# Window and global attention block with layer norm and gated channel mixing

A Trainium2 kernel in raw Bass, and a series of changes to it. Each change is traced through the code, then its result is given.

The kernel handles 16 chunks of 512 tokens, each cut into four windows of 128. After a set-up over the four batches, `walk` runs one `step` per window on every engine: chunks 0 to 2 plainly, ten chunks in a loop of two chunks per trip, then the rest plus two draining chunks. A step works on several windows at once: the current one, `t` one window back, `o` two, `l` three and `f` seven. The tensor engine fills the PSUM buffers `S`, `T`, `V`, `A`, `B` and `C`, the scalar and vector engines empty them, GpSimd works in SBUF, and the sync engine moves the split q and k through DRAM into the two `stack` buffers. Nothing but semaphores orders the engines, and `Chunk.count` turns a chunk and a window into the number of increments to await.

## The inputs

The reference program's inputs, by name, type and shape:

~~~text
L0_attn_x: float32 [4, 2048, 256]
L0_attn_wq: float32 [256, 256]
L0_attn_bq: float32 [256]
L0_attn_wk: float32 [256, 256]
L0_attn_bk: float32 [256]
L0_attn_wv: float32 [256, 256]
L0_attn_bv: float32 [256]
L0_attn_wo: float32 [256, 256]
L0_attn_bo: float32 [256]
L0_ffn_W_r: float32 [256, 256]
L0_ffn_W_k: float32 [256, 256]
L0_ffn_W_v: float32 [256, 256]
L0_ffn_mu_r: float32 [256]
L0_ffn_mu_k: float32 [256]
~~~

## The kernel

This version passes the check below. Parts that the changes do not touch are left out, as marked.

~~~python
import concourse.bass as bass
from concourse import mybir
from contextlib import ExitStack
BATCH, SEQ, HID, HEADS = 4, 2048, 256, 16
HEAD = HID // HEADS
WIN = 128
GLOB = 64
GAP = SEQ // GLOB
GPW = WIN // GAP
CW = 4
CT = CW * WIN
CHUNKS = BATCH * SEQ // CT
CPB = SEQ // CT
KC = HID // 128
GH = 4
NG = HEADS // GH
VW = HEAD + 1
NV = HEADS * VW
COR = NV + HEADS
QPART = [0, 0, 0, 1, 1, 2]
KPART = [0, 1, 2, 0, 1, 0]
NPROD = len(QPART)
SROWS = NPROD * HEAD
SCALE = HEAD ** -0.5
EPS = 1e-5
class Chunk:
    def __init__(self, i, c):
        self.i, self.c = i, c
        self.p = c % 2
    def shift(self, d):
        return Chunk(self.i, self.c + d)
    def exists(self):
        return self.i is not None or 0 <= self.c < CHUNKS
    def is_first(self):
        return self.i is None and self.c == 0
    def number(self):
        return self.c if self.i is None else self.i * 2 + self.c
    def count(self, per_chunk, more):
        if self.i is None:
            return self.c * per_chunk + more
        assert self.c * per_chunk + more > 0
        return self.i * (2 * per_chunk) + (self.c * per_chunk + more)
    def half_count(self, per_chunk):
        if self.i is None:
            return (self.c // 2 + 1) * per_chunk
        return self.i * per_chunk + (self.c // 2 + 1) * per_chunk
def back(ch, w, d):
    q, r = divmod(w - d, CW)
    return ch.shift(q), r
def upto(eng, sem, value):
    if isinstance(value, int) and value <= 0:
        return
    eng.wait_ge(sem, value)
LOOP_FROM, LOOP_TIMES, LAST = 3, 5, CHUNKS + 2
def walk(eng, step):
    for c in range(LOOP_FROM):
        for w in range(CW):
            step(Chunk(None, c), w)
    with eng.Fori(0, LOOP_TIMES) as i:
        for c in range(LOOP_FROM, LOOP_FROM + 2):
            for w in range(CW):
                step(Chunk(i, c), w)
    for c in range(LOOP_FROM + 2 * LOOP_TIMES, LAST):
        for w in range(CW):
            step(Chunk(None, c), w)
def build(nc, x, xT, xgT, wq, wk, wv, wo, wr, wk2, wv2, bqk, bv, bo, mu_rk, out):
    f32, bf16 = mybir.dt.float32, mybir.dt.bfloat16
    ALU, ACT, AX = mybir.AluOpType, mybir.ActivationFunctionType, mybir.AxisListType
# ... lines 69 to 72 left out
    parts_dram = nc.dram_tensor("parts_dram", (2, 2, KC, 3, 128, CT), bf16, kind="Internal").ap()
    cor_dram = nc.dram_tensor("cor_dram", (BATCH * GLOB, COR), f32, kind="Internal").ap()
    vsum_dram = nc.dram_tensor("vsum_dram", (CHUNKS, NV), f32, kind="Internal").ap()
# ... lines 76 to 78 left out
    with ctx:
        def sb(name, shape, dt=f32):
            return ctx.enter_context(nc.sbuf_tensor(name, shape, dt))
        def pb(name, shape):
            return ctx.enter_context(nc.psum_tensor(name, shape, f32))
        def sem(name):
            return ctx.enter_context(nc.semaphore(name))
        W = {k: sb("w_" + k, [128, KC, HID]) for k in ("q", "k", "v", "o", "r", "k2", "v2")}
        W_DRAM = dict(q=wq, k=wk, v=wv, o=wo, r=wr, k2=wk2, v2=wv2)
# ... lines 88 to 164 left out
        S = pb("S", [128, 2, 512])
        T = pb("T", [128, 2, 512])
        V = pb("V", [128, 512])
        A = pb("A", [128, 512])
        B = pb("B", [128, 512])
        C = pb("C", [128, 512])
# ... lines 171 to 190 left out
        g_exp = sem("g_exp")
        g_cor = sem("g_cor")
        g_tr = sem("g_tr")
        g_cT = sem("g_cT")
        g_num = sem("g_num")
        g_row = sem("g_row")
        g_stored = [sem(f"g_stored{p}") for p in range(2)]
        x_summed = sem("x_summed")
        vs_proj = sem("vs_proj")
        vs_done = sem("vs_done")
        qk_mm = sem("qk_mm")
        v_mm = sem("v_mm")
        s_mm = sem("s_mm")
# ... lines 204 to 248 left out
            def __init__(self, eng, semaphore):
                self.eng, self.sem, self.n = eng, semaphore, 0
            def link(self, ins):
                self.n += 1
                ins.then_inc(self.sem, 1)
            def after(self):
                self.eng.wait_ge(self.sem, self.n)
            def restart(self):
                if self.n:
                    self.after()
                    self.eng.sem_clear(self.sem)
                    self.n = 0
        N_FIRST, N_REST = 6, 6
        block = ctx.enter_context(nc.Block())
        @block.sync
        def _(sp):
# ... lines 265 to 269 left out
            def load_xT(ch):
                if not ch.exists():
                    return
                upto(sp, v_mm, ch.count(CW, -CW))
                sp.dma_start(xT_sb[:, ch.p, :, :], xT_v[bass.ds(ch.number(), 1)].rearrange("o p k t -> p (o k) t")
                             ).then_inc(xT_in[ch.p], 16)
            def load_tokens(ch):
                if not ch.exists():
                    return
                upto(sp, other_done, ch.count(CW, -CW))
                n = bass.ds(ch.number(), 1)
                sp.dma_start(cor[0:WIN:GAP, ch.p, :, :], cor_v[n].rearrange("o r w f -> r (o w) f")
                             ).then_inc(cor_in[ch.p], 16)
                sp.dma_start(vsum[:, ch.p, :], vsum_dram[n].rearrange("o f -> (o f)").partition_broadcast(128)
                             ).then_inc(cor_in[ch.p], 16)
            def load_x(ch, half):
                upto(sp, x_bo_done, ch.count(CW, -CW + 2 * (half + 1)))
                sp.dma_start(x_sb[:, 2 * half:2 * half + 2, :],
                             x_tok[bass.ds(ch.number(), 1)].rearrange("o p w f -> p (o w) f")[:, 2 * half:2 * half + 2, :]
                             ).then_inc(x_in[half], 16)
            load_xT(Chunk(None, 0))
            for k in range(2):
                sp.dma_start(sum_in[k], xT_b[0, :, k, :]).then_inc(sum_loaded[k], 16)
            for k in ("o", "r", "k2", "v2"):
                sp.dma_start(W[k][:, :, :], W_DRAM[k].rearrange("(k p) n -> p k n", p=128)).then_inc(w_in, 16)
            sp.dma_start(mu[:, :, :], mu_rk).then_inc(w_in, 16)
            sp.dma_start(bo_row[:, :], bo.partition_broadcast(128)).then_inc(w_in, 16)
            def now(value):
                return value if isinstance(value, int) else sp.snap(sp.to_reg(value))
            def restack(m, un):
                kind, g = un % 2, un // 2
                if un == 0:
                    read_at = now(m.count(CW * NG, -CW * NG))
                split_at = now(m.count(4, un + 1))
                stored_at = now(m.count(4 * 16, 16 * (un + 1)))
                if un == 0:
                    upto(sp, t_mm, read_at)
                sp.wait_ge(parts_done, split_at)
                sp.dma_start(parts_dram[m.p, kind, g].rearrange("s p t -> p s t"), parts[:, un % 2, :, :]
                             ).then_inc(parts_out, 16)
                sp.wait_ge(parts_out, stored_at)
                for pr, s in enumerate(KPART if kind else QPART):
                    sp.dma_start(stack[m.p][kind][HEAD * pr:HEAD * (pr + 1), 8 * g:8 * g + 8, :],
                                 parts_dram[m.p, kind, g, s].rearrange("(h d) t -> d h t", d=HEAD)
                                 ).then_inc(stack_in[m.p], 16)
            for un in range(4):
                restack(Chunk(None, 0), un)
            for b in range(BATCH):
                if b + 1 < BATCH:
                    for k in range(KC):
                        sp.wait_ge(x_summed, KC * b + k + 1)
                        sp.dma_start(sum_in[k], xT_b[b + 1, :, k, :]).then_inc(sum_loaded[k], 16)
                sp.wait_ge(g_row, b + 1)
                sp.dma_start(cor_dram[b * GLOB:(b + 1) * GLOB, :], g_out[:, b % 2, :]).then_inc(g_stored[b % 2], 16)
            sp.wait_ge(vs_done, 1)
            for c in range(CPB):
                sp.dma_start(vsum_v[c], vs_sb[:, :]).then_inc(scratch_out, 16)
            for p in range(2):
                sp.wait_ge(g_stored[p], 16 * BATCH // 2)
            sp.wait_ge(scratch_out, 16 * CPB)
            load_tokens(Chunk(None, 0))
            load_xT(Chunk(None, 1))
            def step(ch, w):
                nxt = ch.shift(1)
                if w == 0:
                    load_xT(ch.shift(2))
                if w % 2 == 0 and ch.exists():
                    load_x(ch, w // 2)
                if w == 2:
                    load_tokens(nxt)
                if w < 2 and nxt.exists():
                    restack(nxt, 2 * w)
                    restack(nxt, 2 * w + 1)
                f, fw = back(ch, w, 7)
                if f.exists():
                    sp.wait_ge(o_done, f.count(CW, fw + 1))
                    n = bass.ds(f.number(), 1)
                    sp.dma_start(out_tok[n].rearrange("o p w f -> p (o w) f")[:, fw, :], o_sb[:, fw % 2, :]
                                 ).then_inc(y_out[fw % 2], 16)
            walk(sp, step)
            for p in range(2):
                sp.wait_ge(y_out[p], 16 * CHUNKS * CW // 2)
        @block.tensor
        def _(pe):
            mm, tr = nc.tensor.matmul, nc.tensor.transpose
            def project(dst, lhs, rhs):
                for kc in range(KC):
                    last = mm(dst, lhs(kc), rhs(kc), start=(kc == 0), stop=(kc == KC - 1))
                return last
# ... lines 359 to 363 left out
            def unit(m, un):
                kind, g = un % 2, un // 2
                if un == 0:
                    pe.wait_ge(xT_in[m.p], m.half_count(16))
                    upto(pe, va_done, m.count(CW, 0))
                else:
                    pe.wait_ge(rest_done, m.count(4, un))
                project(A[:, :], lambda kc: W["qk"[kind]][:, kc, 128 * g:128 * g + 128],
                        lambda kc: xT_sb[:, m.p, kc, :]).then_inc(qk_mm, 1)
            def v_unit(m, w):
                project(A[:, 0:HID], lambda kc: xT_sb[:, m.p, kc, WIN * w:WIN * (w + 1)],
                        lambda kc: W["v"][:, kc, :]).then_inc(v_mm, 1)
# ... lines 376 to 413 left out
            def scores(ch, w, g):
                if w == 0 and g == 0:
                    pe.wait_ge(stack_in[ch.p], ch.half_count(16 * 4 * NPROD))
                upto(pe, smax_done, ch.count(CW * NG, NG * w + g - 1))
                q, k = stack[ch.p]
                tok = slice(WIN * w, WIN * (w + 1))
                for j in range(GH):
                    h = GH * g + j
                    last = mm(S[:, g % 2, WIN * j:WIN * (j + 1)], q[0:SROWS, h, tok], k[0:SROWS, h, tok],
                              start=True, stop=True)
                last.then_inc(s_mm, 1)
            def scores_T(ch, w, g):
                if g == 0:
                    pe.wait_ge(mT_sb, ch.count(CW, w + 1))
                upto(pe, exp_done, ch.count(CW * NG, NG * w + g - 1))
                q, k = stack[ch.p]
                tok = slice(WIN * w, WIN * (w + 1))
                for j in range(GH):
                    h = GH * g + j
                    dst = T[:, g % 2, WIN * j:WIN * (j + 1)]
                    mm(dst, k[0:SROWS, h, tok], q[0:SROWS, h, tok], start=True, stop=False)
                    last = mm(dst, sel[:, h:h + 1].broadcast_to([3 * HEADS, WIN]), mT[:, w % 2, :], start=False, stop=True)
                last.then_inc(t_mm, 1)
            def times_v(ch, w, g):
                pe.wait_ge(exp_done, ch.count(CW * NG, NG * w + g + 1))
                if g == 0:
                    upto(pe, av_sb, ch.count(CW, w))
                for j in range(GH):
                    h = GH * g + j
                    last = mm(V[32 * j:32 * (j + 1), WIN * g:WIN * (g + 1)], va_all[:, ch.p, w, VW * h:VW * h + 32],
                              pT[:, w % 2, h, :], start=True, stop=True)
                if g == NG - 1:
                    last.then_inc(pv_mm, 1)
            def step(ch, w):
                nxt, prev = ch.shift(1), ch.shift(-1)
                s, t = ch.exists(), back(ch, w, 1)
                o, l = back(ch, w, 2), back(ch, w, 3)
                f = back(ch, w, 7)
                f_before = back(ch, w, 8)
                if s:
                    scores(ch, w, 0)
                    scores(ch, w, 1)
                if l[0].exists():
                    pe.wait_ge(x1_done, l[0].count(CW, l[1] + 1))
                    for kc in range(KC):
                        last = tr(B[:, 128 * kc:128 * (kc + 1)],
                                  x1[:, 4 * l[0].p + l[1], 128 * kc:128 * (kc + 1)], ident[:, :])
                    last.then_inc(x1T_mm, 1)
                if nxt.exists():
                    if w < 2:
                        unit(nxt, 2 * w)
                    elif w == 2:
                        pe.wait_ge(rest_done, nxt.count(4, 4))
                        v_unit(nxt, 0)
                if w == 3 and prev.exists():
                    pe.wait_ge(relu_done, prev.count(KC, 1))
                    project(A[:, :], lambda kc: W["k2"][:, kc, 128:256], lambda kc: xk[:, kc, :]).then_inc(k2_mm, 1)
                if t[0].exists():
                    if f_before[0].exists():
                        pe.wait_ge(v2_used, f_before[0].count(CW, f_before[1] + 1))
                    else:
                        upto(pe, vwin_sb, t[0].count(CW, t[1]))
                    pe.wait_ge(m_parts_done, t[0].count(CW, t[1] + 1))
                    tr(C[:, 0:64].bitcast(bf16), m_parts[:, t[1] % 2, :, :].rearrange("p s h -> p (s h)"),
                       ident_h[:, :]).then_inc(mT_mm, 1)
                if o[0].exists():
                    upto(pe, x1T_sb, o[0].count(CW, o[1]))
                    pe.wait_ge(av_sb, o[0].count(CW, o[1] + 1))
                    for g in range(NG):
                        last = tr(B[:, 128 * g:128 * (g + 1)], av[:, o[1] % 2, WIN * g:WIN * (g + 1)], ident[:, :])
                    last.then_inc(avT_mm, 1)
                if s:
                    scores(ch, w, 2)
                    scores(ch, w, 3)
                if t[0].exists():
                    scores_T(*t, 0)
                    scores_T(*t, 1)
                    mm(C[:, 0:NV], ones[:, :], va[:, t[0].p, t[1], :, 0:VW], start=True, stop=True
                       ).then_inc(vwin_mm, 1)
                if nxt.exists():
# ... lines 494 to 504 left out
                if o[0].exists():
                    pe.wait_ge(att_done, o[0].count(CW, o[1] + 1))
                    for kc in range(KC):
                        last = tr(B[:, 128 * kc:128 * (kc + 1)], att[:, o[1] % 2, 128 * kc:128 * (kc + 1)],
                                  ident[:, :])
                    last.then_inc(attT_mm, 1)
                if t[0].exists():
                    scores_T(*t, 2)
                    times_v(*t, 0)
                if o[0].exists():
                    pe.wait_ge(attT_sb, o[0].count(CW, o[1] + 1))
                    project(B[:, 0:HID], lambda kc: attT[:, o[1] % 2, kc, :], lambda kc: W["o"][:, kc, :]
                            ).then_inc(wo_mm, 1)
                if t[0].exists():
                    scores_T(*t, 3)
                    times_v(*t, 1)
                if f[0].exists():
                    if t[0].exists():
                        pe.wait_ge(vwin_sb, t[0].count(CW, t[1] + 1))
                    else:
                        pe.wait_ge(v2_used, f_before[0].count(CW, f_before[1] + 1))
                    pe.wait_ge(mix_done, f[0].count(2, 2))
                    project(C[:, 0:HID], lambda kc: xr[:, kc, WIN * f[1]:WIN * (f[1] + 1)],
                            lambda kc: W["r"][:, kc, :]).then_inc(r_mm, 1)
                if t[0].exists():
                    times_v(*t, 2)
                    times_v(*t, 3)
                if nxt.exists() and w == 3:
                    pe.wait_ge(va_done, nxt.count(CW, 3))
                    v_unit(nxt, 3)
                if w == 2 and prev.exists():
                    if nxt.exists():
                        pe.wait_ge(va_done, nxt.count(CW, 2))
                    else:
                        pe.wait_ge(relu_done, prev.count(KC, 0))
                    pe.wait_ge(mix_done, prev.count(2, 1))
                    project(A[:, :], lambda kc: W["k2"][:, kc, 0:128], lambda kc: xk[:, kc, :]).then_inc(k2_mm, 1)
                if f[0].exists():
                    pe.wait_ge(th_done, f[0].count(CW, f[1] + 1))
                    pe.wait_ge(kact_done, f[0].count(KC, KC))
                    project(C[:, 0:HID], lambda kc: kact[:, kc, WIN * f[1]:WIN * (f[1] + 1)],
                            lambda kc: W["v2"][:, kc, :]).then_inc(v2_mm, 1)
            pe.wait_ge(const_done, 2)
            pe.wait_ge(w_in, 16 * N_REST)
            walk(pe, step)
        @block.scalar
        def _(act):
            fn = nc.scalar.activation
            act.wait_ge(xg_in, 16 * N_FIRST)
            banks = [S[:, 0], S[:, 1], T[:, 0], T[:, 1]]
            for n in range(4):
                kind, g = n // 2, n % 2
                act.wait_ge(g_proj, n + 1)
                fn((gk if kind else gq)[:, g, :], banks[n][:, 0:HID], ACT.Identity,
                   bias=b_col[:, kind, g:g + 1]).then_inc(g_qk, 1)
            def first_part(m, un):
                kind, g = un % 2, un // 2
                act.wait_ge(qk_mm, m.count(4, un + 1))
                upto(act, parts_out, m.count(64, 16 * (un - 1)))
                fn(parts[:, un % 2, 0, :], A[:, :], ACT.Identity, bias=b_col[:, kind, g:g + 1]).then_inc(part1, 1)
            for un in range(4):
                first_part(Chunk(None, 0), un)
            def sum_x(b):
                for kc in range(KC):
                    act.wait_ge(sum_loaded[kc], 16 * (b + 1))
                    fn(sum_in[kc], sum_in[kc], ACT.Identity,
                       accum_out=xsum[:, kc, b:b + 1]).then_inc(x_summed, 1)
            for b in range(BATCH):
                act.wait_ge(g_arg, b + 1)
                fn(gs2[b % 2], gs2[b % 2], ACT.Exp, scale=SCALE)
                fn(gs1[b % 2], gs1[b % 2], ACT.Exp, scale=SCALE).then_inc(g_exp, 1)
                sum_x(b)
                act.wait_ge(g_tr, b + 1)
                fn(gcT[b % 2], T[0:GLOB, :, :].rearrange("p a t -> p (a t)"), ACT.Copy).then_inc(g_cT, 1)
            def step(ch, w):
                nxt, prev = ch.shift(1), ch.shift(-1)
                s, t = ch.exists(), back(ch, w, 1)
                o, l = back(ch, w, 2), back(ch, w, 3)
                f = back(ch, w, 7)
                if l[0].exists():
                    act.wait_ge(x1T_mm, l[0].count(CW, l[1] + 1))
                    if l[1] == 0:
                        upto(act, mix_done, l[0].count(2, -2))
                    fn(x1T[:, l[0].p, :, 1 + WIN * l[1]:1 + WIN * (l[1] + 1)],
                       B[:, 0:HID].rearrange("p (k t) -> p k t", k=KC), ACT.Copy).then_inc(x1T_sb, 1)
                if nxt.exists() and w < 2:
                    first_part(nxt, 2 * w)
                if w == 3 and prev.exists():
                    act.wait_ge(k2_mm, prev.count(KC, 2))
                    fn(kact[:, 1, :], A[:, :], ACT.Relu).then_inc(relu_done, 1)
                if t[0].exists():
                    act.wait_ge(mT_mm, t[0].count(CW, t[1] + 1))
                    fn(mT[:, t[1] % 2, :], C[0:3 * HEADS, 0:64].bitcast(bf16), ACT.Copy).then_inc(mT_sb, 1)
                def exps(g):
                    act.wait_ge(t_mm, t[0].count(CW * NG, NG * t[1] + g + 1))
                    if g == 0:
                        upto(act, pv_mm, t[0].count(CW, t[1] - 1))
                    fn(pT[:, t[1] % 2, GH * g:GH * (g + 1), :], T[:, g % 2, :].rearrange("p (h q) -> p h q", h=GH),
                       ACT.Exp, scale=SCALE).then_inc(exp_done, 1)
                if t[0].exists():
                    exps(0)
                    exps(1)
                    act.wait_ge(vwin_mm, t[0].count(CW, t[1] + 1))
                    upto(act, other_done, t[0].count(CW, t[1] - 1))
                    fn(vwin[:, t[1] % 2, :], C[:, 0:NV], ACT.Copy).then_inc(vwin_sb, 1)
                if nxt.exists() and w < 2:
                    first_part(nxt, 2 * w + 1)
                if o[0].exists():
                    act.wait_ge(attT_mm, o[0].count(CW, o[1] + 1))
                    fn(attT[:, o[1] % 2, :, :], B[:, 0:HID].rearrange("p (k t) -> p k t", k=KC), ACT.Copy
                       ).then_inc(attT_sb, 1)
                if t[0].exists():
                    exps(2)
                    exps(3)
                if f[0].exists():
                    act.wait_ge(r_mm, f[0].count(CW, f[1] + 1))
                    upto(act, v2_used, f[0].count(CW, f[1] - 1))
                    fn(th[:, f[1] % 2, :], C[:, 0:HID], ACT.Tanh, scale=0.5).then_inc(th_done, 1)
                if t[0].exists():
                    act.wait_ge(pv_mm, t[0].count(CW, t[1] + 1))
                    upto(act, avT_mm, t[0].count(CW, t[1] - 1))
                    fn(av[:, t[1] % 2, :], V[:, :], ACT.Copy).then_inc(av_sb, 1)
                if s:
                    act.wait_ge(m_diff_done, ch.count(CW, w + 1))
                    upto(act, other_done, ch.count(CW, w - 1))
                    fn(e_zero[:, w % 2, :], negm[:, w % 2, :], ACT.Exp, scale=SCALE)
                    fn(e_cor[:, w % 2, :], m_diff[:, w % 2, :], ACT.Exp, scale=SCALE).then_inc(e_done, 1)
                if w == 2 and prev.exists():
                    act.wait_ge(k2_mm, prev.count(KC, 1))
                    upto(act, v2_mm, prev.count(CW, 0))
                    fn(kact[:, 0, :], A[:, :], ACT.Relu).then_inc(relu_done, 1)
            walk(act, step)
        @block.vector
        def _(dve):
            v = nc.vector
            chain = Chain(dve, dve_seq)
            v.memset(va_all[:, :, :, :], 1.0).then_inc(dve_const, 1)
            v.memset(cor[:, :, :, :], 0.0).then_inc(dve_const, 1)
            v.memset(gv[:, :, :, :], 1.0).then_inc(dve_const, 1)
            v.memset(vs_sb[:, :], float(SEQ)).then_inc(dve_const, 1)
            v.memset(keep[:, :], 1.0).then_inc(dve_const, 1)
            dve.wait_ge(dve_const, 5)
            v.memset(keep[:, 0:CHUNKS:CPB], 0.0).then_inc(dve_const, 1)
            dve.wait_ge(dve_const, 6)
            dve.wait_ge(const_done, 1)
# ... lines 650 to 653 left out
            def rest_of(m, un):
                kind, g = un % 2, un // 2
                dve.wait_ge(part1, m.count(4, un + 1))
                upto(dve, parts_done, m.count(4, un - 1))
                v.scalar_tensor_tensor(rest[:, un % 2, :], A[:, :], b_col[:, kind, g:g + 1], parts[:, un % 2, 0, :],
                                       ALU.add, ALU.subtract).then_inc(rest_done, 1)
            def v_out(m, w):
                dve.wait_ge(v_mm, m.count(CW, w + 1))
                upto(dve, pv_mm, m.count(CW, -2 * CW + w + 1))
                upto(dve, vwin_mm, m.count(CW, -2 * CW + w + 1))
                v.tensor_tensor(va[:, m.p, w, :, 0:HEAD], A[:, 0:HID].rearrange("p (h d) -> p h d", h=HEADS),
                                bv_row[:, :].rearrange("p (h d) -> p h d", h=HEADS), ALU.add).then_inc(va_done, 1)
# ... lines 666 to 668 left out
                v_out(Chunk(None, 0), w)
            for b in range(BATCH):
                p = b % 2
                row = g_out[:, p, NV:COR]
                dve.wait_ge(g_score, b + 1)
                if b >= 2:
                    dve.wait_ge(g_stored[p], 16 * (b // 2))
                sc = S[0:GLOB, :, :].rearrange("p a (h t) -> p (a h) t", t=GLOB)
                s2 = gs2[p].rearrange("p (h t) -> p h t", t=GLOB)
                s1 = gs1[p].rearrange("p (h t) -> p h t", t=GLOB)
                blk = same[:, :].unsqueeze(1).broadcast_to([GLOB, HEADS, GLOB])
                chain.link(v.scalar_tensor_tensor(s2, blk, 1.0, sc, ALU.add, ALU.mult))
                chain.link(v.tensor_tensor(s1, blk, sc, ALU.mult))
# ... lines 682 to 690 left out
                v.tensor_tensor(gv[:, p, :, 0:HEAD], V[0:GLOB, 0:HID].rearrange("p (h d) -> p h d", h=HEADS),
                                bv_row[0:GLOB, :].rearrange("p (h d) -> p h d", h=HEADS), ALU.add).then_inc(g_v, 1)
                dve.wait_ge(g_exp, b + 1)
                v.tensor_tensor(gc[p], gs2[p], gs1[p], ALU.subtract).then_inc(g_cor, 1)
                dve.wait_ge(g_num, b + 1)
                v.tensor_copy(g_out[:, p, 0:NV], B[0:GLOB, 0:NV]).then_inc(g_row, 1)
            dve.wait_ge(vs_proj, 1)
            v.scalar_tensor_tensor(vs_sb[:, :].rearrange("p (h d) -> p h d", h=HEADS)[:, :, 0:HEAD],
# ... lines 699 to 702 left out
            v.tensor_scalar(one_mu[:, :, :], mu[:, :, :], -1.0, 1.0, ALU.mult, ALU.add).then_inc(one_mu_done, 1)
            def step(ch, w):
                if w == 0:
                    chain.restart()
                nxt, prev = ch.shift(1), ch.shift(-1)
                s = ch.exists()
                o, l = back(ch, w, 2), back(ch, w, 3)
                f = back(ch, w, 7)
                wp, op, fp = w % 2, o[1] % 2, f[1] % 2
                def maximum(g):
                    dve.wait_ge(s_mm, ch.count(CW * NG, NG * w + g + 1))
                    v.tensor_reduce(smax[:, wp, GH * g:GH * (g + 1)],
                                    S[:, g % 2, :].rearrange("p (h k) -> p h k", h=GH), AX.X, ALU.max,
                                    negate=True).then_inc(smax_done, 1)
                if w == 3 and prev.exists():
                    upto(dve, r_mm, prev.count(CW, 0))
                    for kc in range(KC):
                        dve.wait_ge(mix_a_done, prev.count(2 * KC, KC + kc + 1))
                        last = v.scalar_tensor_tensor(xr[:, kc, :], x1T[:, prev.p, kc, 1:CT + 1],
                                                      mu[:, 0, kc:kc + 1], mix_a[:, kc, :], ALU.mult, ALU.add)
                    last.then_inc(mix_done, 1)
                if s:
                    maximum(0)
                    maximum(1)
                if nxt.exists():
                    if w < 2:
                        rest_of(nxt, 2 * w)
                    elif w == 2:
                        v_out(nxt, 0)
                if o[0].exists():
                    dve.wait_ge(avT_mm, o[0].count(CW, o[1] + 1))
                    dve.wait_ge(other_done, o[0].count(CW, o[1] + 1))
                    chain.link(v.tensor_tensor(num[:, op, :, :],
                                               B[:, :].rearrange("p (h d) -> p h d", h=HEADS)[:, :, 0:VW],
                                               other[:, op, :].rearrange("p (h d) -> p h d", h=HEADS), ALU.add))
                    chain.after()
                    chain.link(v.reciprocal(rden[:, op, :], num[:, op, :, HEAD]))
                    chain.after()
                    v.tensor_tensor(att[:, op, :].rearrange("p (h d) -> p h d", h=HEADS), num[:, op, :, 0:HEAD],
                                    rden[:, op, :].unsqueeze(2).broadcast_to([128, HEADS, HEAD]), ALU.mult
                                    ).then_inc(att_done, 1)
                if s:
                    maximum(2)
                    maximum(3)
                    if w == 0:
                        dve.wait_ge(cor_in[ch.p], ch.half_count(32))
                    dve.wait_ge(smax_done, ch.count(CW * NG, NG * (w + 1)))
                    upto(dve, e_done, ch.count(CW, w - 1))
                    upto(dve, m_parts_done, ch.count(CW, w - 1))
                    v.tensor_tensor(negm[:, wp, :], smax[:, wp, :], cor[:, ch.p, w, NV:COR], ALU.min
                                    ).then_inc(negm_done, 1)
                if nxt.exists():
                    if w < 2:
                        rest_of(nxt, 2 * w + 1)
                    elif w == 2:
                        v_out(nxt, 1)
                    else:
                        v_out(nxt, 2)
                if o[0].exists():
                    dve.wait_ge(wo_mm, o[0].count(CW, o[1] + 1))
                    dve.wait_ge(x_bo_done, o[0].count(CW, o[1] + 1))
                    chain.link(v.tensor_tensor(y[:, op, :], B[:, 0:HID], x_bo[:, op, :], ALU.add))
# ... lines 765 to 770 left out
                if o[0].exists():
                    dve.wait_ge(rs1_done, o[0].count(CW, o[1] + 1))
                    v.tensor_scalar(x1[:, 4 * o[0].p + o[1], :], y[:, op, :], mv1[:, op, 0:1], rs1[:, op, :],
                                    ALU.subtract, ALU.mult).then_inc(x1_done, 1)
                if w == 2 and prev.exists():
                    dve.wait_ge(x1T_sb, prev.count(CW, CW))
                    if not prev.is_first():
                        n = prev.number()
# ... lines 779 to 806 left out
        def _(pool):
# ... lines 808 to 832 left out
            g_.memset(ones[:, :], 1.0).then_inc(const_done, 1)
            pool.wait_ge(const_done, 2)
            def split(m, un):
                chain.link(g_.tensor_copy(parts[:, un % 2, 1, :], rest[:, un % 2, :]))
                chain.after()
                g_.tensor_tensor(parts[:, un % 2, 2, :], rest[:, un % 2, :], parts[:, un % 2, 1, :], ALU.subtract
                                 ).then_inc(parts_done, 1)
            for un in range(4):
                pool.wait_ge(rest_done, un + 1)
                split(Chunk(None, 0), un)
            pool.wait_ge(w_in, 16 * N_REST)
            pool.wait_ge(one_mu_done, 1)
            def rstd(ve, rs, mv, done):
                chain.link(g_.tensor_tensor(ve, mv, eps[:, :], ALU.add))
                chain.after()
                g_.tensor_tensor(rs, ve, minus_half[:, :], ALU.pow).then_inc(done, 1)
            def step(ch, w):
                if w == 0:
                    chain.restart()
                nxt, prev = ch.shift(1), ch.shift(-1)
                s, t = ch.exists(), back(ch, w, 1)
                o, l = back(ch, w, 2), back(ch, w, 3)
                f = back(ch, w, 7)
                wp, tp, op, fp = w % 2, t[1] % 2, o[1] % 2, f[1] % 2
                if nxt.exists() and w < 2:
                    pool.wait_ge(rest_done, nxt.count(4, 2 * w + 1))
                if w == 3 and prev.exists():
                    pool.wait_ge(relu_done, prev.count(KC, 2))
                    g_.tensor_tensor(kact[:, 1, :], kact[:, 1, :], kact[:, 1, :], ALU.mult
                                     ).then_inc(kact_done, 1)
                if o[0].exists():
                    if o[1] % 2 == 0:
                        pool.wait_ge(x_in[o[1] // 2], o[0].count(16, 16))
                    upto(pool, mv1_done, o[0].count(CW, o[1] - 1))
                    g_.tensor_tensor(x_bo[:, op, :], x_sb[:, o[1], :], bo_row[:, :], ALU.add
# ... lines 868 to 870 left out
                if s:
                    pool.wait_ge(negm_done, ch.count(CW, w + 1))
                    upto(pool, e_done, ch.count(CW, w - 1))
                    upto(pool, mT_mm, ch.count(CW, w - 1))
# ... lines 875 to 881 left out
                    chain.after()
                    g_.tensor_tensor(m_parts[:, wp, 2, :], m_rest[:, wp, :], m_parts[:, wp, 1, :], ALU.subtract
                                     ).then_inc(m_parts_done, 1)
                if t[0].exists():
                    pool.wait_ge(vwin_sb, t[0].count(CW, t[1] + 1))
                    pool.wait_ge(e_done, t[0].count(CW, t[1] + 1))
                    if nxt.exists() and w < 2:
                        pool.wait_ge(rest_done, nxt.count(4, 2 * w + 2))
                    if t[1] == 0:
                        pool.wait_ge(cor_in[t[0].p], t[0].half_count(32))
                    h3 = "p (h d) -> p h d"
                    ez = e_zero[:, tp, :].unsqueeze(2).broadcast_to([128, HEADS, VW])
                    ec = e_cor[:, tp, :].unsqueeze(2).broadcast_to([128, HEADS, VW])
                    chain.link(g_.tensor_tensor(t_rest[:, :], vsum[:, t[0].p, :], vwin[:, tp, :], ALU.subtract))
# ... lines 896 to 900 left out
                    chain.link(g_.tensor_tensor(t_rest[:, :].rearrange(h3, h=HEADS),
                                                t_rest[:, :].rearrange(h3, h=HEADS), ez, ALU.mult))
                    chain.after()
                    upto(pool, att_done, t[0].count(CW, t[1] - 1))
                    g_.tensor_tensor(other[:, tp, :], t_rest[:, :], t_cor[:, :], ALU.add).then_inc(other_done, 1)
                elif nxt.exists() and w < 2:
                    pool.wait_ge(rest_done, nxt.count(4, 2 * w + 2))
                    split(nxt, 2 * w + 1)
                if o[0].exists():
                    pool.wait_ge(mv1_done, o[0].count(CW, o[1] + 1))
                    rstd(ve1[:, op, :], rs1[:, op, :], mv1[:, op, 1:2], rs1_done)
                if w == 2 and prev.exists():
                    pool.wait_ge(halo_done, prev.count(1, 1))
                    for which in (1, 0):
                        for kc in range(KC):
                            if which == 0:
                                pool.wait_ge(mix_done, prev.count(2, 1))
                            g_.tensor_tensor(mix_a[:, kc, :], x1T[:, prev.p, kc, 0:CT],
                                             one_mu[:, which, kc:kc + 1].broadcast_to([128, CT]), ALU.mult
                                             ).then_inc(mix_a_done, 1)
                    pool.wait_ge(relu_done, prev.count(KC, 1))
                    g_.tensor_tensor(kact[:, 0, :], kact[:, 0, :], kact[:, 0, :], ALU.mult
                                     ).then_inc(kact_done, 1)
                if f[0].exists():
                    pool.wait_ge(mv2_done, f[0].count(CW, f[1] + 1))
                    rstd(ve2[:, fp, :], rs2[:, fp, :], mv2[:, fp, 1:2], rs2_done)
            walk(pool, step)
def kernel(L0_attn_x, L0_attn_wq, L0_attn_bq, L0_attn_wk, L0_attn_bk, L0_attn_wv, L0_attn_bv, L0_attn_wo, L0_attn_bo,
# ... lines 929 to 944 left out
    aps = {k: nc.dram_tensor(k, a.shape, mb.dt.from_np(a.dtype), kind="ExternalInput").ap() for k, a in arrays.items()}
    out = nc.dram_tensor("out", (BATCH * SEQ, HID), mb.dt.float32, kind="ExternalOutput").ap()
# ... lines 947 to 950 left out
~~~

## The check

Each version is built for the chip and then run in the instruction-level simulator with its race detector on. The run must end, and the outputs must be finite and agree with the reference within bounds. A version can fail by a data race (a PSUM bank conflict among them), a semaphore race, a deadlock, NaN or inf, wrong values, a read of memory that it has not written, or a refusal by the build. The simulator fills memory that was never written with NaN and refuses most reads of bytes that still belong to an earlier tile.

## Change 1, to the kernel above

~~~diff
--- before.py
+++ after.py
@@ -476,15 +476,15 @@
                     pe.wait_ge(m_parts_done, t[0].count(CW, t[1] + 1))
                     tr(C[:, 0:64].bitcast(bf16), m_parts[:, t[1] % 2, :, :].rearrange("p s h -> p (s h)"),
                        ident_h[:, :]).then_inc(mT_mm, 1)
+                if s:
+                    scores(ch, w, 2)
+                    scores(ch, w, 3)
                 if o[0].exists():
                     upto(pe, x1T_sb, o[0].count(CW, o[1]))
                     pe.wait_ge(av_sb, o[0].count(CW, o[1] + 1))
                     for g in range(NG):
                         last = tr(B[:, 128 * g:128 * (g + 1)], av[:, o[1] % 2, WIN * g:WIN * (g + 1)], ident[:, :])
                     last.then_inc(avT_mm, 1)
-                if s:
-                    scores(ch, w, 2)
-                    scores(ch, w, 3)
                 if t[0].exists():
                     scores_T(*t, 0)
                     scores_T(*t, 1)
@@ -510,14 +510,7 @@
                     last.then_inc(attT_mm, 1)
                 if t[0].exists():
                     scores_T(*t, 2)
-                    times_v(*t, 0)
-                if o[0].exists():
-                    pe.wait_ge(attT_sb, o[0].count(CW, o[1] + 1))
-                    project(B[:, 0:HID], lambda kc: attT[:, o[1] % 2, kc, :], lambda kc: W["o"][:, kc, :]
-                            ).then_inc(wo_mm, 1)
-                if t[0].exists():
                     scores_T(*t, 3)
-                    times_v(*t, 1)
                 if f[0].exists():
                     if t[0].exists():
                         pe.wait_ge(vwin_sb, t[0].count(CW, t[1] + 1))
~~~

The change moves `scores` 2 and 3 ahead of the `av` transposes, and takes `times_v` 0 and 1 and the `W["o"]` projection into `B` out of the tensor engine's step. Two things are to be checked: whether every column of `V` that the `av` copy reads is written for its window, and whether `wo_mm` reaches each count that the vector engine awaits.

`times_v` with group `g` writes `V[32 * j:32 * (j + 1), WIN * g:WIN * (g + 1)]`, so its four calls cover 128 columns each on all 128 partitions. The diff deletes the calls for groups 0 and 1, columns 0 to 255. Groups 2 and 3 remain, and group 3 still raises `pv_mm`. The scalar engine therefore passes `act.wait_ge(pv_mm, t[0].count(CW, t[1] + 1))` in step (0, 1) and runs `fn(av[:, t[1] % 2, :], V[:, :], ACT.Copy)` over all 512 columns. Set-up reads `V[0:GLOB, 0:HID]`, which is 64 partitions; on partitions 64 to 127 the printed lines write no product into the columns 0 to 255. The copy reads memory that was never written.

`wo_mm` was raised by the deleted projection with `W["o"]`. The vector engine's `dve.wait_ge(wo_mm, o[0].count(CW, o[1] + 1))` first asks for 1 in step (0, 2), where `o` is window 0, and would stay parked there. That is a second fault, but the copy of `V` for window 0 belongs to step (0, 1), one step earlier, so the unwritten read is met first.

Verdict: it reads memory that it has not written, or goes out of bounds.

Result: the version read memory that it had not written, or went out of bounds.

~~~text
RuntimeError: Attempt to read data for psum tensor V (id: 3) accessed memory that's partially uninitialized
~~~

## Change 2, to the kernel above

~~~diff
--- before.py
+++ after.py
@@ -38,7 +38,6 @@
     def count(self, per_chunk, more):
         if self.i is None:
             return self.c * per_chunk + more
-        assert self.c * per_chunk + more > 0
         return self.i * (2 * per_chunk) + (self.c * per_chunk + more)
     def half_count(self, per_chunk):
         if self.i is None:
@@ -51,7 +50,7 @@
     if isinstance(value, int) and value <= 0:
         return
     eng.wait_ge(sem, value)
-LOOP_FROM, LOOP_TIMES, LAST = 3, 5, CHUNKS + 2
+LOOP_FROM, LOOP_TIMES, LAST = 2, 6, CHUNKS + 2
 def walk(eng, step):
     for c in range(LOOP_FROM):
         for w in range(CW):
@@ -447,18 +446,12 @@
             def step(ch, w):
                 nxt, prev = ch.shift(1), ch.shift(-1)
                 s, t = ch.exists(), back(ch, w, 1)
-                o, l = back(ch, w, 2), back(ch, w, 3)
+                o = back(ch, w, 2)
                 f = back(ch, w, 7)
                 f_before = back(ch, w, 8)
                 if s:
                     scores(ch, w, 0)
                     scores(ch, w, 1)
-                if l[0].exists():
-                    pe.wait_ge(x1_done, l[0].count(CW, l[1] + 1))
-                    for kc in range(KC):
-                        last = tr(B[:, 128 * kc:128 * (kc + 1)],
-                                  x1[:, 4 * l[0].p + l[1], 128 * kc:128 * (kc + 1)], ident[:, :])
-                    last.then_inc(x1T_mm, 1)
                 if nxt.exists():
                     if w < 2:
                         unit(nxt, 2 * w)
@@ -532,6 +525,12 @@
                 if nxt.exists() and w == 3:
                     pe.wait_ge(va_done, nxt.count(CW, 3))
                     v_unit(nxt, 3)
+                if o[0].exists():
+                    pe.wait_ge(x1_done, o[0].count(CW, o[1] + 1))
+                    for kc in range(KC):
+                        last = tr(B[:, 128 * kc:128 * (kc + 1)],
+                                  x1[:, 4 * o[0].p + o[1], 128 * kc:128 * (kc + 1)], ident[:, :])
+                    last.then_inc(x1T_mm, 1)
                 if w == 2 and prev.exists():
                     if nxt.exists():
                         pe.wait_ge(va_done, nxt.count(CW, 2))
@@ -629,6 +628,12 @@
                     upto(act, other_done, ch.count(CW, w - 1))
                     fn(e_zero[:, w % 2, :], negm[:, w % 2, :], ACT.Exp, scale=SCALE)
                     fn(e_cor[:, w % 2, :], m_diff[:, w % 2, :], ACT.Exp, scale=SCALE).then_inc(e_done, 1)
+                if o[0].exists():
+                    act.wait_ge(x1T_mm, o[0].count(CW, o[1] + 1))
+                    if o[1] == 0:
+                        upto(act, mix_done, o[0].count(2, -2))
+                    fn(x1T[:, o[0].p, :, 1 + WIN * o[1]:1 + WIN * (o[1] + 1)],
+                       B[:, 0:HID].rearrange("p (k t) -> p k t", k=KC), ACT.Copy).then_inc(x1T_sb, 1)
                 if w == 2 and prev.exists():
                     act.wait_ge(k2_mm, prev.count(KC, 1))
                     upto(act, v2_mm, prev.count(CW, 0))
@@ -706,7 +711,7 @@
                     chain.restart()
                 nxt, prev = ch.shift(1), ch.shift(-1)
                 s = ch.exists()
-                o, l = back(ch, w, 2), back(ch, w, 3)
+                o = back(ch, w, 2)
                 f = back(ch, w, 7)
                 wp, op, fp = w % 2, o[1] % 2, f[1] % 2
                 def maximum(g):
@@ -851,7 +856,7 @@
                     chain.restart()
                 nxt, prev = ch.shift(1), ch.shift(-1)
                 s, t = ch.exists(), back(ch, w, 1)
-                o, l = back(ch, w, 2), back(ch, w, 3)
+                o = back(ch, w, 2)
                 f = back(ch, w, 7)
                 wp, tp, op, fp = w % 2, t[1] % 2, o[1] % 2, f[1] % 2
                 if nxt.exists() and w < 2:
~~~

The change drops the assert in `count`, starts the loop at chunk 2, moves the `x1` transposes to window `o` later in the step, and adds a scalar-engine copy into `x1T` for `o`. Two things are to be checked: whether counts formed for chunk 0 inside the loop are right, and whether each scalar-engine read of `B` into `x1T`, with its `x1T_sb` increment, matches one transpose.

The loop now starts at `c` = 2. There, `back(ch, w, 7)` at `w` = 0 is window 1 of chunk 0, and `f[0].count(CW, f[1] - 1)` is 8i + 0. On the first trip the `v2_used` wait asks for 0, and on trip i for the 8i windows before chunk 2i. Those are the right numbers; the dropped assert would have refused the zero.

The tensor engine transposes window `o` once per step and raises `x1T_mm` once. The scalar engine has the new copy for `o` at the end of the step and keeps its copy for `l` at the head of the next, which is the same window. For window 0 both ask for `x1T_mm` 1, and the `mix_done` target is -2, so it is skipped. Both write `x1T[:, 0, :, 1:129]`, and no semaphore shows the first write finished before the second: a data race on `x1T`.

The first copy's increment alone opens `upto(pe, x1T_sb, o[0].count(CW, o[1]))` of step (0, 3), exposing `B` while the second copy reads it. The second copy stands next in the scalar queue with its wait met, so `x1T` breaks first.

Verdict: it fails with a data race.

Result: the version failed with a data race.

~~~text
RaceCondition: Single-core race (core 0)
WRITE(x1T) without proper synchronization with prior op WRITE(x1T) which is Activation instruction #54, but this WRITE is only synchronized with Activation instructions through #50.
Prior Instruction I-3748 : ACT Activation wait:S[x1T_mm]>=1 out=[dt.float32@x1T_set+1:[[2052, 128], [513, 2], [1, 128]]] in=[dt.float32@B_set:[[512, 128], [1, 256]], 0, 1, 0] func=ActivationFunctionType.Copy  update:S[x1T_sb]++1
Current Instruction I-3750 : ACT Activation wait:S[x1T_mm]>=1 out=[dt.float32@x1T_set+1:[[2052, 128], [513, 2], [1, 128]]] in=[dt.float32@B_set:[[512, 128], [1, 256]], 0, 1, 0] func=ActivationFunctionType.Copy  update:S[x1T_sb]++1
~~~

## Change 3, to the kernel above

~~~diff
--- before.py
+++ after.py
@@ -38,7 +38,6 @@
     def count(self, per_chunk, more):
         if self.i is None:
             return self.c * per_chunk + more
-        assert self.c * per_chunk + more > 0
         return self.i * (2 * per_chunk) + (self.c * per_chunk + more)
     def half_count(self, per_chunk):
         if self.i is None:
@@ -51,7 +50,7 @@
     if isinstance(value, int) and value <= 0:
         return
     eng.wait_ge(sem, value)
-LOOP_FROM, LOOP_TIMES, LAST = 3, 5, CHUNKS + 2
+LOOP_FROM, LOOP_TIMES, LAST = 2, 6, CHUNKS + 2
 def walk(eng, step):
     for c in range(LOOP_FROM):
         for w in range(CW):
@@ -194,7 +193,7 @@
         g_cT = sem("g_cT")
         g_num = sem("g_num")
         g_row = sem("g_row")
-        g_stored = [sem(f"g_stored{p}") for p in range(2)]
+        g_stored = sem("g_stored")
         x_summed = sem("x_summed")
         vs_proj = sem("vs_proj")
         vs_done = sem("vs_done")
@@ -320,12 +319,11 @@
                         sp.wait_ge(x_summed, KC * b + k + 1)
                         sp.dma_start(sum_in[k], xT_b[b + 1, :, k, :]).then_inc(sum_loaded[k], 16)
                 sp.wait_ge(g_row, b + 1)
-                sp.dma_start(cor_dram[b * GLOB:(b + 1) * GLOB, :], g_out[:, b % 2, :]).then_inc(g_stored[b % 2], 16)
+                sp.dma_start(cor_dram[b * GLOB:(b + 1) * GLOB, :], g_out[:, b % 2, :]).then_inc(g_stored, 16)
             sp.wait_ge(vs_done, 1)
             for c in range(CPB):
                 sp.dma_start(vsum_v[c], vs_sb[:, :]).then_inc(scratch_out, 16)
-            for p in range(2):
-                sp.wait_ge(g_stored[p], 16 * BATCH // 2)
+            sp.wait_ge(g_stored, 16 * BATCH)
             sp.wait_ge(scratch_out, 16 * CPB)
             load_tokens(Chunk(None, 0))
             load_xT(Chunk(None, 1))
@@ -447,18 +445,12 @@
             def step(ch, w):
                 nxt, prev = ch.shift(1), ch.shift(-1)
                 s, t = ch.exists(), back(ch, w, 1)
-                o, l = back(ch, w, 2), back(ch, w, 3)
+                o = back(ch, w, 2)
                 f = back(ch, w, 7)
                 f_before = back(ch, w, 8)
                 if s:
                     scores(ch, w, 0)
                     scores(ch, w, 1)
-                if l[0].exists():
-                    pe.wait_ge(x1_done, l[0].count(CW, l[1] + 1))
-                    for kc in range(KC):
-                        last = tr(B[:, 128 * kc:128 * (kc + 1)],
-                                  x1[:, 4 * l[0].p + l[1], 128 * kc:128 * (kc + 1)], ident[:, :])
-                    last.then_inc(x1T_mm, 1)
                 if nxt.exists():
                     if w < 2:
                         unit(nxt, 2 * w)
@@ -532,6 +524,12 @@
                 if nxt.exists() and w == 3:
                     pe.wait_ge(va_done, nxt.count(CW, 3))
                     v_unit(nxt, 3)
+                if o[0].exists():
+                    pe.wait_ge(x1_done, o[0].count(CW, o[1] + 1))
+                    for kc in range(KC):
+                        last = tr(B[:, 128 * kc:128 * (kc + 1)],
+                                  x1[:, 4 * o[0].p + o[1], 128 * kc:128 * (kc + 1)], ident[:, :])
+                    last.then_inc(x1T_mm, 1)
                 if w == 2 and prev.exists():
                     if nxt.exists():
                         pe.wait_ge(va_done, nxt.count(CW, 2))
@@ -579,14 +577,8 @@
             def step(ch, w):
                 nxt, prev = ch.shift(1), ch.shift(-1)
                 s, t = ch.exists(), back(ch, w, 1)
-                o, l = back(ch, w, 2), back(ch, w, 3)
+                o = back(ch, w, 2)
                 f = back(ch, w, 7)
-                if l[0].exists():
-                    act.wait_ge(x1T_mm, l[0].count(CW, l[1] + 1))
-                    if l[1] == 0:
-                        upto(act, mix_done, l[0].count(2, -2))
-                    fn(x1T[:, l[0].p, :, 1 + WIN * l[1]:1 + WIN * (l[1] + 1)],
-                       B[:, 0:HID].rearrange("p (k t) -> p k t", k=KC), ACT.Copy).then_inc(x1T_sb, 1)
                 if nxt.exists() and w < 2:
                     first_part(nxt, 2 * w)
                 if w == 3 and prev.exists():
@@ -629,6 +621,12 @@
                     upto(act, other_done, ch.count(CW, w - 1))
                     fn(e_zero[:, w % 2, :], negm[:, w % 2, :], ACT.Exp, scale=SCALE)
                     fn(e_cor[:, w % 2, :], m_diff[:, w % 2, :], ACT.Exp, scale=SCALE).then_inc(e_done, 1)
+                if o[0].exists():
+                    act.wait_ge(x1T_mm, o[0].count(CW, o[1] + 1))
+                    if o[1] == 0:
+                        upto(act, mix_done, o[0].count(2, -2))
+                    fn(x1T[:, o[0].p, :, 1 + WIN * o[1]:1 + WIN * (o[1] + 1)],
+                       B[:, 0:HID].rearrange("p (k t) -> p k t", k=KC), ACT.Copy).then_inc(x1T_sb, 1)
                 if w == 2 and prev.exists():
                     act.wait_ge(k2_mm, prev.count(KC, 1))
                     upto(act, v2_mm, prev.count(CW, 0))
@@ -672,7 +670,7 @@
                 row = g_out[:, p, NV:COR]
                 dve.wait_ge(g_score, b + 1)
                 if b >= 2:
-                    dve.wait_ge(g_stored[p], 16 * (b // 2))
+                    dve.wait_ge(g_stored, 16 * (b - 1))
                 sc = S[0:GLOB, :, :].rearrange("p a (h t) -> p (a h) t", t=GLOB)
                 s2 = gs2[p].rearrange("p (h t) -> p h t", t=GLOB)
                 s1 = gs1[p].rearrange("p (h t) -> p h t", t=GLOB)
@@ -706,7 +704,7 @@
                     chain.restart()
                 nxt, prev = ch.shift(1), ch.shift(-1)
                 s = ch.exists()
-                o, l = back(ch, w, 2), back(ch, w, 3)
+                o = back(ch, w, 2)
                 f = back(ch, w, 7)
                 wp, op, fp = w % 2, o[1] % 2, f[1] % 2
                 def maximum(g):
@@ -851,7 +849,7 @@
                     chain.restart()
                 nxt, prev = ch.shift(1), ch.shift(-1)
                 s, t = ch.exists(), back(ch, w, 1)
-                o, l = back(ch, w, 2), back(ch, w, 3)
+                o = back(ch, w, 2)
                 f = back(ch, w, 7)
                 wp, tp, op, fp = w % 2, t[1] % 2, o[1] % 2, f[1] % 2
                 if nxt.exists() and w < 2:
~~~

The change starts the loop at chunk 2, moves the `x1` transposes and their copy into `x1T` to window `o`, and replaces the two `g_stored` semaphores by one. Two things are to be checked: whether a wait on `g_stored` proves that the store it stands for has landed, and whether `B` is free when the moved transposes write it and is copied before its next write.

The sync engine stores `g_out[:, b % 2, :]` once `g_row` reaches b + 1, and store 1 has no wait for store 0. The vector engine raises `g_row` to 2 at the end of its pass for b = 1. Only then, at b = 2, does it reach `dve.wait_ge(g_stored, 16 * (b - 1))`, a wait for 16 that stands for store 0. Both stores can be in flight at that point.

By the Trainium skill's page "DMA: Bandwidth & Descriptors", a 64-row transfer runs on 16 engines that each add 1, and two transfers sharing a semaphore mix their counts. Eleven increments of store 0 and five of store 1 also make 16. The vector engine may then rewrite slot 0 of `g_out` under store 0. The wait can be met by either store: a semaphore race, during set-up.

`B` holds. `x1_done` follows the read of `B` into `y`; the moved copy raises `x1T_sb` once per window; and the next `av` transposes wait for one such count per earlier window.

Verdict: it fails with a semaphore race.

Result: the version failed with a semaphore race.

~~~text
SemaphoreRace: DVE (I-4662) waits for semaphore $132 g_stored >= 16, which can be met by SP (I-108) (incremented it to 16) and also by SP (I-114) (incremented it to 32): on hardware the wait may pass after either.
~~~

## Change 4, to the kernel above

~~~diff
--- before.py
+++ after.py
@@ -38,7 +38,6 @@
     def count(self, per_chunk, more):
         if self.i is None:
             return self.c * per_chunk + more
-        assert self.c * per_chunk + more > 0
         return self.i * (2 * per_chunk) + (self.c * per_chunk + more)
     def half_count(self, per_chunk):
         if self.i is None:
@@ -447,18 +446,12 @@
             def step(ch, w):
                 nxt, prev = ch.shift(1), ch.shift(-1)
                 s, t = ch.exists(), back(ch, w, 1)
-                o, l = back(ch, w, 2), back(ch, w, 3)
+                o = back(ch, w, 2)
                 f = back(ch, w, 7)
                 f_before = back(ch, w, 8)
                 if s:
                     scores(ch, w, 0)
                     scores(ch, w, 1)
-                if l[0].exists():
-                    pe.wait_ge(x1_done, l[0].count(CW, l[1] + 1))
-                    for kc in range(KC):
-                        last = tr(B[:, 128 * kc:128 * (kc + 1)],
-                                  x1[:, 4 * l[0].p + l[1], 128 * kc:128 * (kc + 1)], ident[:, :])
-                    last.then_inc(x1T_mm, 1)
                 if nxt.exists():
                     if w < 2:
                         unit(nxt, 2 * w)
@@ -532,6 +525,12 @@
                 if nxt.exists() and w == 3:
                     pe.wait_ge(va_done, nxt.count(CW, 3))
                     v_unit(nxt, 3)
+                if o[0].exists():
+                    pe.wait_ge(x1_done, o[0].count(CW, o[1] + 1))
+                    for kc in range(KC):
+                        last = tr(B[:, 128 * kc:128 * (kc + 1)],
+                                  x1[:, 4 * o[0].p + o[1], 128 * kc:128 * (kc + 1)], ident[:, :])
+                    last.then_inc(x1T_mm, 1)
                 if w == 2 and prev.exists():
                     if nxt.exists():
                         pe.wait_ge(va_done, nxt.count(CW, 2))
@@ -579,14 +578,8 @@
             def step(ch, w):
                 nxt, prev = ch.shift(1), ch.shift(-1)
                 s, t = ch.exists(), back(ch, w, 1)
-                o, l = back(ch, w, 2), back(ch, w, 3)
+                o = back(ch, w, 2)
                 f = back(ch, w, 7)
-                if l[0].exists():
-                    act.wait_ge(x1T_mm, l[0].count(CW, l[1] + 1))
-                    if l[1] == 0:
-                        upto(act, mix_done, l[0].count(2, -2))
-                    fn(x1T[:, l[0].p, :, 1 + WIN * l[1]:1 + WIN * (l[1] + 1)],
-                       B[:, 0:HID].rearrange("p (k t) -> p k t", k=KC), ACT.Copy).then_inc(x1T_sb, 1)
                 if nxt.exists() and w < 2:
                     first_part(nxt, 2 * w)
                 if w == 3 and prev.exists():
@@ -629,6 +622,12 @@
                     upto(act, other_done, ch.count(CW, w - 1))
                     fn(e_zero[:, w % 2, :], negm[:, w % 2, :], ACT.Exp, scale=SCALE)
                     fn(e_cor[:, w % 2, :], m_diff[:, w % 2, :], ACT.Exp, scale=SCALE).then_inc(e_done, 1)
+                if o[0].exists():
+                    act.wait_ge(x1T_mm, o[0].count(CW, o[1] + 1))
+                    if o[1] == 0:
+                        upto(act, mix_done, o[0].count(2, -2))
+                    fn(x1T[:, o[0].p, :, 1 + WIN * o[1]:1 + WIN * (o[1] + 1)],
+                       B[:, 0:HID].rearrange("p (k t) -> p k t", k=KC), ACT.Copy).then_inc(x1T_sb, 1)
                 if w == 2 and prev.exists():
                     act.wait_ge(k2_mm, prev.count(KC, 1))
                     upto(act, v2_mm, prev.count(CW, 0))
@@ -706,7 +705,7 @@
                     chain.restart()
                 nxt, prev = ch.shift(1), ch.shift(-1)
                 s = ch.exists()
-                o, l = back(ch, w, 2), back(ch, w, 3)
+                o = back(ch, w, 2)
                 f = back(ch, w, 7)
                 wp, op, fp = w % 2, o[1] % 2, f[1] % 2
                 def maximum(g):
@@ -851,7 +850,7 @@
                     chain.restart()
                 nxt, prev = ch.shift(1), ch.shift(-1)
                 s, t = ch.exists(), back(ch, w, 1)
-                o, l = back(ch, w, 2), back(ch, w, 3)
+                o = back(ch, w, 2)
                 f = back(ch, w, 7)
                 wp, tp, op, fp = w % 2, t[1] % 2, o[1] % 2, f[1] % 2
                 if nxt.exists() and w < 2:
~~~

The change drops the assert in `count` and moves the `x1` transposes into `B` and their copy into `x1T` from window `l` to window `o`, later in the step. Two things are to be checked: whether the `x1_done` and `x1T_mm` waits at their new places close no cycle among the engines, and whether `B` and `x1T` are overwritten only after their last readers.

The moved transposes wait for `x1_done` of `o`, which the vector engine raises in the same step behind `s_mm`, `wo_mm`, `x_bo_done` and `rs1_done`. Scores 2 and 3 and the `W["o"]` projection stand higher in the tensor step. GpSimd raises `rs1_done` after `mv1_done`; its lines above need, among others, `negm_done`, `vwin_sb`, the previous step's `e_done` and, at `w` = 3, `relu_done` for a `k2` product that the tensor engine issues higher in the step. The scalar copy follows `exps(3)`, the tanh and the `av` copy, whose producers all precede the transposes. No wait leads back to the transposes. The smallest `o[0].count(2, -2)` in the loop is 4, so the dropped assert would have passed.

Before the transposes `B` holds the projection. Its reader makes `y`, and `x1` is computed from `y`, so `x1_done` covers that read. Afterwards the next step's `av` transposes write `B`, behind `upto(pe, x1T_sb, o[0].count(CW, o[1]))`, one increment per earlier window.

Slot `c % 2` of `x1T` is rewritten once `mix_done` reaches 2c - 2, the second increment of chunk c - 2. That one stands behind all four `mix_a_done` increments of that chunk, so both readers in the printed lines have finished.

Verdict: it passes the check.

Result: the version passed the check.

## Change 5, on top of change 4

~~~diff
--- before.py
+++ after.py
@@ -50,7 +50,7 @@
     if isinstance(value, int) and value <= 0:
         return
     eng.wait_ge(sem, value)
-LOOP_FROM, LOOP_TIMES, LAST = 3, 5, CHUNKS + 2
+LOOP_FROM, LOOP_TIMES, LAST = 2, 6, CHUNKS + 2
 def walk(eng, step):
     for c in range(LOOP_FROM):
         for w in range(CW):
@@ -294,15 +294,11 @@
             sp.dma_start(mu[:, :, :], mu_rk).then_inc(w_in, 16)
             sp.dma_start(bo_row[:, :], bo.partition_broadcast(128)).then_inc(w_in, 16)
             def now(value):
-                return value if isinstance(value, int) else sp.snap(sp.to_reg(value))
+                return value if isinstance(value, int) else sp.snap(value)
             def restack(m, un):
                 kind, g = un % 2, un // 2
-                if un == 0:
-                    read_at = now(m.count(CW * NG, -CW * NG))
                 split_at = now(m.count(4, un + 1))
                 stored_at = now(m.count(4 * 16, 16 * (un + 1)))
-                if un == 0:
-                    upto(sp, t_mm, read_at)
                 sp.wait_ge(parts_done, split_at)
                 sp.dma_start(parts_dram[m.p, kind, g].rearrange("s p t -> p s t"), parts[:, un % 2, :, :]
                              ).then_inc(parts_out, 16)
~~~

The change starts the loop at chunk 2, passes `value` straight to `sp.snap`, and removes the `t_mm` wait and its `read_at` from `restack`. Two things are to be checked: whether every semaphore target formed in the loop, those through `now` included, is valid and right, and whether `stack[m.p]` is reloaded only after the last `scores_T` read of its previous chunk.

Before the loop `now` hands integers back unchanged. Inside it the smallest `m` is chunk 3, so `split_at` is 8i + 12 + un + 1, and in the printed lines chunk 0 gives a zero target only at `v2_used`, on the first trip. The numbers are right.

`stack[0]` serves chunk 0 and then chunk 2. In step (1, 0) the sync engine runs `restack` for chunk 2, unit 0: it waits for `parts_done` 9, stores, waits for `parts_out` 2 * 64 + 16 = 144, and loads heads 0 to 7 of the q stack, all 512 tokens. Going back from `parts_done` 9 through `rest_done`, `part1` and `qk_mm` leads to `unit(nxt, 0)`, issued in tensor step (1, 0) right after the first two `scores`.

Further down that same step stands `scores_T(*t, 0)`, with `t` window 3 of chunk 0. It reads `q[0:SROWS, h, tok]` for heads 0 to 3, tokens 384 to 511. Nothing in the load's chain proves that this read is over. The deleted `upto(sp, t_mm, read_at)` asked for 32 - 16 = 16, all of chunk 0's `scores_T` groups. The load's write of `stack[0]` races with that read.

Verdict: it fails with a data race.

Result: the version failed with a data race.

~~~text
RaceCondition: Single-core race (core 0)
WRITE(stack0q) without proper synchronization with prior op READ(stack0q) which is PE instruction #444, but this WRITE is only synchronized with PE instructions through #430. The current op is SDMA packets on HWDGE queue of SP (qSPDynamicHW) engines 0,1,2,3,4,5,6,7,8,9,10,11,12,13,14,15 (#96 on engine 0).
Prior Instruction I-1112 :  PE Matmult wait:S[exp_done]>=11 out=[dt.float32@T_set:[[1024, 128], [1, 128]]] in=[dt.bfloat16@stack0q_set+384:[[8192, 96], [1, 128]], dt.bfloat16@stack0k_set+384:[[8192, 96], [1, 128]]] start_tensor_calc=True stop_tensor_calc=False tile_size=(128, 128) tile_position=(0, 0) 
[cut]
~~~

## Change 6, to the kernel above

~~~diff
--- before.py
+++ after.py
@@ -453,12 +453,6 @@
                 if s:
                     scores(ch, w, 0)
                     scores(ch, w, 1)
-                if l[0].exists():
-                    pe.wait_ge(x1_done, l[0].count(CW, l[1] + 1))
-                    for kc in range(KC):
-                        last = tr(B[:, 128 * kc:128 * (kc + 1)],
-                                  x1[:, 4 * l[0].p + l[1], 128 * kc:128 * (kc + 1)], ident[:, :])
-                    last.then_inc(x1T_mm, 1)
                 if nxt.exists():
                     if w < 2:
                         unit(nxt, 2 * w)
@@ -532,6 +526,12 @@
                 if nxt.exists() and w == 3:
                     pe.wait_ge(va_done, nxt.count(CW, 3))
                     v_unit(nxt, 3)
+                if o[0].exists():
+                    pe.wait_ge(x1_done, o[0].count(CW, o[1] + 1))
+                    for kc in range(KC):
+                        last = tr(B[:, 128 * kc:128 * (kc + 1)],
+                                  x1[:, 4 * o[0].p + o[1], 128 * kc:128 * (kc + 1)], ident[:, :])
+                    last.then_inc(x1T_mm, 1)
                 if w == 2 and prev.exists():
                     if nxt.exists():
                         pe.wait_ge(va_done, nxt.count(CW, 2))
@@ -706,7 +706,7 @@
                     chain.restart()
                 nxt, prev = ch.shift(1), ch.shift(-1)
                 s = ch.exists()
-                o, l = back(ch, w, 2), back(ch, w, 3)
+                o = back(ch, w, 2)
                 f = back(ch, w, 7)
                 wp, op, fp = w % 2, o[1] % 2, f[1] % 2
                 def maximum(g):
@@ -851,7 +851,7 @@
                     chain.restart()
                 nxt, prev = ch.shift(1), ch.shift(-1)
                 s, t = ch.exists(), back(ch, w, 1)
-                o, l = back(ch, w, 2), back(ch, w, 3)
+                o = back(ch, w, 2)
                 f = back(ch, w, 7)
                 wp, tp, op, fp = w % 2, t[1] % 2, o[1] % 2, f[1] % 2
                 if nxt.exists() and w < 2:
~~~

The change moves the tensor engine's `x1` transposes into `B` from window `l` to window `o`, later in the step, and leaves the scalar engine's copy into `x1T` at `l`. Two things are to be checked: whether `B` keeps the transposed window until that copy in the following step, and whether the `x1_done` wait at its new place can always be met.

After the moved transposes the tensor engine's step goes on to `A` for `k2` and `C` for `v2`. The next step issues `scores` into `S`, units into `A` and the `m_parts` transpose into `C`; then come the `av` transposes into `B`. Call that later step s. There `o` is window s - 2, and `upto(pe, x1T_sb, o[0].count(CW, o[1]))` asks for s - 2 copies, windows 0 to s - 3. The last of them is `l` in step s, exactly the window transposed in step s - 1. The scalar copy at the head of step s awaits its `x1T_mm` and raises `x1T_sb` once, so `B` is kept until it is read.

`x1_done` for `o` is raised by the vector engine in the same step. It needs `s_mm` for groups 2 and 3 and `wo_mm`, which the tensor engine raises above the new wait, and `rs1_done` from GpSimd, whose lines above it need, among others, `negm_done`, `vwin_sb`, the previous step's `e_done` and, at `w` = 3, `relu_done` for a `k2` product that the tensor engine issues higher in the step. None needs the moved transposes, so the wait is met. It also follows the read of `B` into `y`, so nothing unread is overwritten.

Verdict: it passes the check.

Result: the version passed the check.
